# A change to a kernel

A Trainium2 kernel in raw Bass. Each change is traced through the code before it is run; then its result is given, and at the end why.

## The inputs

From the reference program:

~~~python
kernel_name = 'mk_adaln_d1_jaxref_r4_91c680'
~~~

The reference program's inputs, by name, type and shape:

~~~text
L0_attn_x: float32 [16, 512, 256]
L0_attn_Wq: float32 [512, 256]
L0_attn_Wkv_down: float32 [64, 256]
L0_attn_Wk_up: float32 [512, 64]
L0_attn_Wv_up: float32 [512, 64]
L0_attn_Wo: float32 [256, 512]
L0_ffn_Wr: float32 [256, 8]
L0_ffn_br: float32 [8]
L0_ffn_W1: float32 [8, 256, 1024]
L0_ffn_b1: float32 [8, 1024]
L0_ffn_W2: float32 [8, 1024, 256]
L0_ffn_b2: float32 [8, 256]
L0_ffn_gamma: float32 [256]
L0_ffn_beta: float32 [256]
L0_ffn_token_mask: int32 [4, 512]
L0_c: float32 [16, 256]
L0_wmod: float32 [256, 1536]
~~~

## The kernel

This version passes the check below. Parts that the changes do not touch are left out, as marked.

~~~python
import math
# ... lines 2 to 8 stand in the diff
NB, T, D = 16, 512, 256
H, R = 8, 64
KC = D // P
TC = T // P
NT = NB * T
NCH = NT // P
E, F = 8, 1024
CAP = -(-NT * 5 // (E * 4))
BLK = 256
SPARES = BLK
EPS = 1e-5
# ... lines 20 to 26 stand in the diff
class Stream:
    def __init__(self, sem, per, step, base):
        self.sem, self.per, self.step, self.base = sem, per, step, base
    def done(self, ins):
        ins.then_inc(self.sem, self.step)
    def wait(self, eng, b, k):
        value = b * (self.per * self.step) + (k + 1) * self.step + self.base
        if not isinstance(value, int) or value > self.base:
            eng.wait_ge(self.sem, value)
def start(eng, streams):
    for stream in streams:
        if stream.base:
            eng.sem_inc(stream.sem, stream.base)
# ... lines 40 to 43 left out
        self.sem, self.parity = sem, parity
    def done(self, ins):
        ins.then_inc(self.sem, 16)
    def wait(self, eng, b):
        eng.wait_ge(self.sem, b * 8 + (16 - 8 * self.parity))
class Chain:
    def __init__(self, eng, sem):
        self.eng, self.sem, self.n = eng, sem, 0
# ... lines 52 to 59 left out
def build_program(nc, ap, out):
    top = ExitStack()
    with top:
        def sb(name, shape, dt=F32, ctx=top):
            return ctx.enter_context(nc.sbuf_tensor(name, shape, dt))
        def sem(name, ctx=top):
            return ctx.enter_context(nc.semaphore(name))
        PS = top.enter_context(nc.psum_tensor("PS", [P, 8, 512], F32))
        h2_dram = nc.dram_tensor("h2_rows", [NT + SPARES, D + E], F32).ap()
        acc_dram = nc.dram_tensor("acc_rows", [NT + SPARES, D], F32).ap()
        mod_dram = nc.dram_tensor("mod_rows", [NB, 5, D], F32).ap()
        m = dict(PS=PS, h2_dram=h2_dram, acc_dram=acc_dram, mod_dram=mod_dram)
        m["X1"] = sb("X1", [P, NCH, D])
        m["IDENT"] = sb("IDENT", [P, P])
        m["LOGITS"] = sb("LOGITS", [P, NCH, E])
        m["SAME"], m["LOWER"] = sb("SAME", [P, P]), sb("LOWER", [P, P])
        for k, shape in (("RANK8", [P, E]), ("IOT", [P, P]), ("SPARE", [P, E * CAP // P]), ("TOK1", [P, 2, NCH]), ("ECOL", [P, 1]),
                         ("PIDX", [P, 1]), ("LOW8", [P, 1]), ("NEED", [P, BASE - 1]), ("NBLEV", [P, NBLV]),
                         ("LEVEL", [P, NDIG, BASE]), ("STEP", [P, NDIG, BASE]), ("MOVE", [P, NDIG, BASE])):
            m[k] = sb(k, shape)
        with ExitStack() as attn:
            def sba(name, shape, dt=F32):
                return sb(name, shape, dt, attn)
            for k, shape, dt in (
# ... lines 84 to 88 left out
                    ("SA", [P, KC, NB], F32), ("CA1", [P, KC, NB], F32),
                    ("K2", [P, 2, T], F32R), ("Q2", [P, H, T], F32R),
# ... lines 91 to 94 left out
        m["GBG"], m["s_gbg"] = sb("GBG", [P, NB, D]), sem("tgbg")
        m["INFO"], m["GATEp"] = sb("INFO", [1, 3 * E + 2], I32), sb("GATEp", [P, 7])
        m["s_w1"], m["s_w2"], m["s_b"] = Stream(sem("fw1"), 1, 16, 0), Stream(sem("fw2"), 1, 16, 0), sem("fb")
        with nc.Block() as block:
            with ExitStack() as kept:
                def sbk(name, shape, dt=F32):
                    return sb(name, shape, dt, kept)
                m["IDX"] = sbk("IDX", [P, E * CAP // P], U32)
# ... lines 103 to 111 left out
def attention(nc, ap, m, sem, sb):
    PS, IDENT, X1, LOGITS = m["PS"], m["IDENT"], m["X1"], m["LOGITS"]
    AH, AL, DH, DL, GH, GL, WR, BR = (m[k] for k in ("AH", "AL", "DH", "DL", "GH", "GL", "WR", "BR"))
    x_rows = ap["L0_attn_x"].rearrange("b (c p) n -> p (b c) n", p=P)
    NHI, NLO = sb("NHI", [P, KC, T], F32R), sb("NLO", [P, KC, T], F32R)
    MODB = sb("MODB", [P, 4, D])
    K1, K2 = sb("K1", [P, 2, T], F32R), m["K2"]
    V1, ONE = m["V1"], m["ONE"]
    Q1, Q2 = sb("Q1", [P, H, T], F32R), m["Q2"]
    NMAX, MROW = sb("NMAX", [P, 2, 2 * TC]), sb("MROW", [2 * TC, P], F32R)
    PF, SF = sb("PF", [P, 2 * TC, T]), sb("SF", [P, 2, 2, T])
    SPAN = (NB - 4) * TC * D
    def late(offset, *shape, rows=P):
        size = math.prod(shape)
        assert offset + size <= SPAN
        flat = X1[0:rows, 4 * TC:NCH, :].rearrange("p c n -> p (c n)")[:, offset:offset + size]
        if len(shape) == 2:
            return flat.rearrange("p (j n) -> p j n", j=shape[0])
        return flat
    WQ, WK, WD = late(0, H, D, rows=R), late(2048, H, R, rows=R), late(2560, D, rows=R)
    C, SG, ST = late(2816, D, rows=NB), late(3072, D, rows=NB), late(3328, KC, NB)
    DIFF, DIFM = late(3360, P).bitcast(I32), late(3488, P).bitcast(I32)
# ... lines 134 to 140 stand in the diff
    modt_ps = PS[:, 1, 0:4 * NB].rearrange("p (j b) -> p j b", j=4)
    wdt_ps = PS[:, 2, 0:KC * R].rearrange("p (k r) -> p k r", k=KC)
    def pair_ps(j):
        return PS[:, 3 * (j // 2), (j % 2) * D:(j % 2 + 1) * D]
    s_c, s_wmt, s_wa, s_wm, s_wo, s_gb, s_wr = (sem(x) for x in ("s_c", "s_wmt", "s_wa", "s_wm", "s_wo", "s_gb", "s_wr"))
    s_id, s_zero, s_const, s_keypad, s_pad, s_diff, s_mask = (sem(x) for x in ("s_id", "s_zero", "s_const", "s_keypad", "s_pad", "s_diff", "s_mask"))
# ... lines 147 to 151 left out
    XF, RDEN = sb("XF", [P, T]), sb("RDEN", [P, T // 32])
    XH, XL = sb("XH", [P, H // 2, T], F32R), sb("XL", [P, H // 2, T], F32R)
    XN1, H2 = sb("XN1", [P, TC, D]), sb("H2", [P, TC, D])
    LTF = sb("LTF", [P, T])
    YT = sb("YT", [P, 2, D])
    NF, H2T = sb("NF", [P, KC, T]), sb("H2T", [P, TC, KC, P])
# ... lines 158 to 162 left out
    def S(name, per, step=1, base=1):
        streams.append(Stream(sem(name), per, step, base))
# ... lines 165 to 180 left out
    s_mdma, m["s_h2out"] = S("mdma", H // 2, 16), S("h2out", 2, 16)
    s_h2out = m["s_h2out"]
    def st_bank(n):
        return PS[:, n % 2, :]
    def mx_bank(n):
        return PS[:, 2 + n % 2, :]
    def num_bank(p):
        return PS[:, 4 + p % 2, :]
# ... lines 189 to 218 left out
    def exists(b):
        return not isinstance(b, int) or 0 <= b < NB
    def job_bank(job):
        return PS[:, 6 + banks[job], :]
    def final(b):
        return isinstance(b, int) and b == NB - 1
    final_den, FINAL_PROJ = mx_bank(0), (0, 1, 3, 4)
    s_hmul2, s_hadd2 = sem("hmul2"), sem("hadd2")
    def proj_bank(b, job):
        return PS[:, FINAL_PROJ[job[1]], :] if final(b) else job_bank(job)
# ... lines 229 to 242 left out
    def batches(eng, body, first=3, looped=NB - 6):
# ... lines 244 to 249 left out
        for b in range(first + looped, NB + 2):
            body(b, b % 2)
    with nc.Block() as block:
        @block.sync
        def _(sp):
            def load_x(b, par, row):
                sp.dma_start(X1[:, bass.ds(row, TC), :], x_rows[:, bass.ds(row, TC), :]
                             ).then_inc(s_xin[par].sem, 16)
# ... lines 258 to 268 left out
            for j, name in enumerate(("L0_ffn_gamma", "L0_ffn_beta")):
                sp.dma_start(GB[:, j, :], ap[name].partition_broadcast(NB)).then_inc(s_gb, 16)
# ... lines 271 to 273 left out
            for row in range(NT, NT + SPARES, P):
                sp.dma_start(m["h2_dram"][row:row + P, :], ZERO).then_inc(s_out, 16)
                sp.dma_start(m["acc_dram"][row:row + P, :], ZERO[:, 0:D]).then_inc(s_out, 16)
            def body(b, par):
                if not (isinstance(b, int) and b == -2) and exists(b + 3):
                    row = snap(sp, (b + 3) * TC)
                    s_stat[0].wait(sp, b + 1, 2 * TC - 1)
                    load_x(b + 3, 1 - par, row)
                for n in range(UNITS):
# ... lines 283 to 297 left out
                    for _, pb in due((MOD_AT,), b, n):
                        row = snap(sp, pb)
                        s_gbb.wait(sp, pb - 1, TC - 1)
                        sp.dma_start(MODB[:, :, :], m["mod_dram"][bass.ds(row, 1), 0:4, :].rearrange("a j n -> (a j) n").partition_broadcast(P)
                                     ).then_inc(s_modin[(par - MOD_AT // UNITS) % 2].sem, 16)
            batches(sp, body)
        @block.gpsimd
        def _(pool):
            pool.memset(IDENT[:, :], 0.0).then_inc(s_id, 1)
            pool.wait_ge(s_id, 1)
            pool.affine_select(out=IDENT[:, :], in_=IDENT[:, :], compare_op=ALU.not_equal, fill=1.0, base=0,
                               pattern=[[-1, P]], channel_multiplier=1).then_inc(s_id, 1)
# ... lines 310 to 314 left out
            pool.iota(DIFF, pattern=[[1, P]], base=P, channel_multiplier=-1).then_inc(s_diff, 1)
# ... lines 316 to 318 left out
            def norm_scale(b):
# ... lines 320 to 322 left out
                cols, k, st = slice(0 if new else TC, 2 * TC if old else TC), scale_of(b), s_norm
                mean, var = MV[:, cols, 0], MV[:, cols, 1]
                v, y, t, nmr = (x[:, cols] for x in (NV, NY, NTMP, NB1))
                eps, half, one5, neg1 = (x[:, cols] for x in (EPSC, HALF, ONE5, NEG1))
# ... lines 327 to 363 left out
            def routing_constants():
                n = [0]
                def link(ins):
                    ins.then_inc(s_rc, 1)
                    n[0] += 1
                    pool.wait_ge(s_rc, n[0])
                f32 = dict(allow_small_or_imprecise_dtypes=True)
                RANK8, IOT, SPARE, TOK1, NEED, NBLEV = (m[x] for x in ("RANK8", "IOT", "SPARE", "TOK1", "NEED", "NBLEV"))
                LEVEL, STEP, MOVE = (m[x] for x in ("LEVEL", "STEP", "MOVE"))
                link(pool.iota(RANK8[:, :], pattern=[[-1, E]], base=E, channel_multiplier=0, **f32))
                link(pool.iota(ECOLI, pattern=[[0, 1]], base=0, channel_multiplier=1))
                link(pool.iota(m["PIDX"][:, :], pattern=[[0, 1]], base=0, channel_multiplier=1, **f32))
# ... lines 376 to 388 stand in the diff
                link(pool.tensor_tensor(COUNT, COUNT, SIGN, ALU.mult))
                link(pool.memset(MID2[:, :, 0:BY_DVE + 1], 0.0))
                for half in range(2):
                    link(pool.memset(MID2[:, half, BY_DVE + 1:], 0.5 * weight(NDIG // 2 * (half + 1) - 1)))
                link(pool.memset(NEED[:, 0:BY_DVE], float(CAP)))
                link(pool.memset(NEED[:, BY_DVE:], float(2 * CAP - NT)))
                for j, blocks in enumerate((0, 0, 2, 3, 4)):
                    link(pool.memset(NBLEV[:, j:j + 1], float(2 * blocks * BLK - NT)))
                for d in range(NDIG):
                    link(pool.tensor_scalar(STEP[:, d, :], SIGN, weight(d), None, ALU.mult))
                    link(pool.tensor_scalar(LEVEL[:, d, :], COUNT, weight(d), None, ALU.mult))
                for half in range(2):
                    rows = slice(NDIG // 2 * half, NDIG // 2 * (half + 1))
                    link(pool.tensor_tensor(LEVEL[:, rows, :], LEVEL[:, rows, :],
                                            MID2[:, half:half + 1, :].broadcast_to([P, NDIG // 2, BASE]), ALU.add))
# ... lines 404 to 407 left out
            def body(b, par):
                for n in range(UNITS):
# ... lines 410 to 420 left out
                    for job in [x for x in ORDER if x[0] == "n1t" and (at_slot(x) + LAG["n1t"]) % UNITS == n]:
                        idx, jb = job[1], b + job[2]
                        if exists(jb):
                            s_nhi.wait(pool, jb, idx)
                            s_q.wait(pool, jb - 1, 3)
                            s_nlo.done(pool.tensor_tensor(NLO[:, idx, :], NF[:, idx, :], NHI[:, idx, :].bitcast(F32),
                                                          ALU.subtract))
                    if n % 8 == (XH_AT + 1) % 8:
                        xb, p = unit(b, n - XH_AT - 1)
                        p = p // 8
                        if exists(xb) and not (final(xb) and p == H // 2 - 1):
                            s_xhi.wait(pool, xb, p)
                            s_proj.wait(pool, xb - 1, TC - 1)
                            s_xlo.done(pool.tensor_tensor(XL[:, p, :], XF[:, :], XH[:, p, :].bitcast(F32), ALU.subtract))
# ... lines 435 to 448 left out
            s_xn2.wait(pool, NB - 1, TC - 1)
            for c in range(TC):
                add_beta(NB - 1, c)
        @block.scalar
        def _(act):
# ... lines 454 to 456 left out
            for j in range(2):
                act.activation(DH[:, :, j * R:(j + 1) * R], wdt_ps, ACT.Copy).then_inc(s_aset, 1)
            act.activation(C[:, 0:1], C[:, 1:2], ACT.Exp)
            def body(b, par):
                for n in range(UNITS):
                    at = (b, n) if isinstance(b, int) else None
                    if at == (-1, 8):
                        act.wait_ge(s_pset, A_DONE)
                        for k in range(KC):
                            act.activation(AH[:, k, :], PS[:, 4 + k, :], ACT.Copy, scale=float(R) ** -0.5).then_inc(s_aset, 1)
                        act.wait_ge(s_dset, SA_DONE)
                    if at == (-1, 12):
                        act.wait_ge(s_pset, WOT_T)
                        for j in range(2):
                            act.activation(WOT[:, 2 * j:2 * j + 2, :], PS[:, 3 * j, :].rearrange("p (j n) -> p j n", j=2),
                                           ACT.Copy).then_inc(s_aset, 1)
                    if at == (-1, 13):
                        act.wait_ge(s_pset, G_DONE)
                        for j in range(2):
                            act.activation(GH[:, 2 * j:2 * j + 2, :], PS[:, 3 * j, :].rearrange("p (j n) -> p j n", j=2),
                                           ACT.Copy).then_inc(s_aset, 1)
                    if at == (-1, 26):
                        act.wait_ge(s_pset, MODS)
                        for j, raw in ((0, PS[0:NB, 1, 0:D]), (2, PS[0:NB, 1, D:2 * D]), (1, PS[0:NB, 0, 0:D]), (4, PS[0:NB, 0, D:2 * D])):
                            act.activation(MR[:, j, :], raw, ACT.Copy).then_inc(s_aset, 1)
# ... lines 482 to 486 left out
                    for job, odds in [(job, odds) for job in ORDER for odds, lag in ACTS.get(job[0], ()) if (at_slot(job) + lag) % UNITS == n]:
# ... lines 488 to 493 left out
                        jp = (par + off) % 2
                        if kind == "mrow":
                            s_mt.wait(act, jb, idx)
                            s_mdma.wait(act, jb, idx - 1)
                            s_mrow.done(act.activation(MROW[:, :], bank[0:2 * TC, 0:P], ACT.Copy))
                        elif kind == "q":
                            s_q.wait(act, jb, idx)
                            s_st.wait(act, jb - 1, 8 * idx + 7)
                            for odd in odds:
                                for half in range(2):
                                    s_qhi.done(act.activation(Q1[half * R:(half + 1) * R, 2 * idx + odd, :],
                                                              bank[odd * R:(odd + 1) * R, :], ACT.Copy))
                        elif kind == "lat":
                            s_lat.wait(act, jb, 0)
                            s_st.wait(act, jb - 2, UNITS - 1)
                            s_latc.done(act.activation(K1[0:R, jp, :], bank[0:R, :], ACT.Copy))
                            s_vt.wait(act, jb - 1, 0)
                            s_latc.done(act.activation(LTF[:, :], bank, ACT.Copy))
                            s_latc.wait(act, jb, 0)
                            s_latc.done(act.activation(K2[0:R, jp, :], K1[0:R, jp, :].bitcast(F32), ACT.Copy))
                        elif kind == "vt":
                            s_vt.wait(act, jb, 0)
                            s_pv.wait(act, jb - 2, TC * (H // 2) - 1)
                            s_v.done(act.activation(V1[:, jp, :, :],
                                                      bank.rearrange("p (c r) -> p c r", c=TC)[:, :, 0:R], ACT.Copy))
                        elif kind == "n1t":
                            s_n1t.wait(act, jb, idx)
                            s_nlo.wait(act, jb - 1, idx)
                            s_nf.done(act.activation(NF[:, idx, :], bank, ACT.Identity,
                                                     bias=m["SA"][:, idx, bass.ds(jb, 1)], scale=m["CA1"][:, idx, bass.ds(jb, 1)]))
# ... lines 524 to 541 left out
                    for c, pb in due(XN2_AT, b, n):
                        s_norm.wait(act, scale_of(pb + 1), NORM_OPS - 1)
                        s_h2out.wait(act, pb - 1, 1)
# ... lines 545 to 556 left out
        def _(dve):
# ... lines 558 to 642 left out
            def body(b, par):
                pb, pp, nb = b - 1, 1 - par, b + 2
                for n in range(UNITS):
# ... lines 646 to 719 left out
                    for c, nb in due([x - 2 * UNITS for x in STAT_AT], b, n) if at is None or b != -1 else [(c, 1) for c in range(TC) if n == 13]:
                        if c == 0:
                            s_xin[par].wait(dve, nb)
# ... lines 723 to 725 left out
        def _(pe):
# ... lines 727 to 770 left out
            def body(b, par):
                for n in range(UNITS):
# ... lines 773 to 800 left out
                    if exists(tb):
                        (p, odd, c), kp = split(u), (par + (n + 1) // UNITS) % 2
# ... lines 803 to 808 left out
                        keys = slice(c * P, (c + 1) * P)
# ... lines 810 to 812 left out
                    if exists(tb):
                        h, c, kp = u // TC, u % TC, (par + (n + AHEAD) // UNITS) % 2
# ... lines 815 to 819 left out
                    for job in JOBS.get(n, []):
# ... lines 821 to 826 left out
                        jp = (par + off) % 2
# ... lines 828 to 830 left out
                        elif kind == "q":
                            s_nhi.wait(pe, jb, KC - 1)
                            s_nlo.wait(pe, jb, KC - 1)
                            cols = slice(2 * idx * R, 2 * (idx + 1) * R)
                            for k in range(KC):
                                last = hi_lo_matmul(pe, bank, (AH[:, k, cols], AL[:, k, cols]),
# ... lines 837 to 877 left out
                    if n % 4 == PV_AT % 4:
                        tb, u = unit(b, n - PV_AT)
                        if exists(tb):
                            p, vp = u // 8, (par + (n - PV_AT) // UNITS) % 2
# ... lines 882 to 912 left out
def route(nc, ap, m, sem, sb, block):
    PS, IDENT, LOGITS = m["PS"], m["IDENT"], m["LOGITS"]
    NS = NCH // TC
    SLOTC = E * CAP // P
    RING = 8
    STEPS = 2 * NCH // RING
    FAR = 4.0 * NT
    EQ, OH1, OH2, L2 = (sb(x, [P, NCH, E]) for x in ("EQ", "OH1", "OH2", "L2"))
    KEY = sb("KEY", [P, TC, NS, E])
    M1, M2, I1, I2, EX, W1, W2, DEN = (sb(x, [P, NCH]) for x in ("M1", "M2", "I1", "I2", "EX", "W1", "W2", "DENr"))
    HI, LO, LOW, SGN, EQT, RANK, SEL, SCAN, DST, ZT = (
        sb(x, [P, T]) for x in ("HI", "LO", "LOW", "SGN", "EQT", "RANK", "SEL", "SCAN", "DST", "ZT"))
    SAME, LOWER, ONES, BEFORE = m["SAME"], m["LOWER"], sb("ONES", [P, P]), sb("BEFORE", [P, P])
    RANK8, IOT, SPARE, TOK1, ECOL, PIDX, LOW8 = (m[x] for x in ("RANK8", "IOT", "SPARE", "TOK1", "ECOL", "PIDX", "LOW8"))
    LEVEL, STEP, MOVE, NEED, NBLEV = (m[x] for x in ("LEVEL", "STEP", "MOVE", "NEED", "NBLEV"))
    CAND, CNTS, NEXTC = sb("CAND", [P, 2, BASE]), sb("CNTS", [P, BASE - 1]), sb("NEXTC", [P, BASE])
    PASS, DIG = sb("PASS", [P, BASE - 1]), sb("DIG", [P, 1])
# ... lines 930 to 971 stand in the diff
        pool.tensor_scalar(PICK[:, :], IOT[:, 0:E], PRIOR[:, 0:1], OVER[:, 0:1], ALU.is_equal, ALU.mult).then_inc(s_nbp, 1)
        pool.tensor_scalar(LASTB[:, :], BLOCKS[:, :], -1.0, None, ALU.add).then_inc(s_nbp, 1)
        pool.wait_ge(s_nbp, 3)
        for j, which in enumerate((PIDX, LASTB, FIRSTB)):
            pool.tensor_scalar(TABLE[:, j * E:(j + 1) * E], PICK[:, :], which[:, :], None, ALU.mult).then_inc(s_nbp, 1)
            pool.wait_ge(s_nbp, 4 + j)
        pool.tensor_scalar(TABLE[:, 3 * E:3 * E + 1], OVER[:, 0:1], 1.0, None, ALU.mult).then_inc(s_nbp, 1)
# ... lines 979 to 992 stand in the diff
        act.wait_ge(s_pool, POOL_CONSTS)
        act.activation(SGN[:, :], HI[:, :], ACT.Sign, bias=ONES[:, 0:1], accum_out=ASG[:, :]).then_inc(s_asg, 1)
        def blocks(d):
            if d == 1:
                act.wait_ge(s_nbt, 1)
                act.activation(TOTAL[:, :], asg_ps, ACT.Copy).then_inc(s_nba, 1)
            if d == 2:
                act.wait_ge(s_nbt, 2)
                act.activation(PRIOR[:, :], prior_ps, ACT.Copy, accum_out=FIRSTB[:, :]).then_inc(s_nba, 1)
                act.activation(JUNKB[:, :], OVER[:, :], ACT.Copy, accum_out=BLOCKS[:, :]).then_inc(s_nba, 1)
        for d in range(NDIG):
            if d % (NDIG // 2) == 0:
                act.wait_ge(s_split, 3 if d else 1)
            act.wait_ge(s_db, d + 1)
            for j in range(BY_DVE + 1, BASE):
                act.activation(JUNK[j - 1][:, :], (LOW if d >= NDIG // 2 else HI)[:, :], ACT.Sign, bias=CAND[:, d % 2, j:j + 1],
                               accum_out=CNTS[:, j - 1:j]).then_inc(s_cnta, 1)
# ... lines 1010 to 1022 stand in the diff
        sp.dma_start(m["B1R"][:, :], ap["L0_ffn_b1"].rearrange("e (f p) -> (e f) p", p=P)).then_inc(m["s_b"], 16)
        sp.dma_start(m["B2"][:, :, :], ap["L0_ffn_b2"].partition_broadcast(P)).then_inc(m["s_b"], 16)
        sp.dma_start(m["GBG"][:, :, :], m["mod_dram"][:, 4, :].partition_broadcast(P)).then_inc(m["s_gbg"], 16)
        sp.wait_ge(s_key, TC)
        rows = m["h2_dram"][0:NT, D:D + E].rearrange("(c q p) e -> q p c e", p=P, q=TC)
        for q in range(TC):
            sp.dma_start(rows[q], KEY[:, q, :, :]).then_inc(s_tab, 16)
        sp.wait_ge(s_info, 1)
# ... lines 1031 to 1037 left out
    def _(pe):
# ... lines 1039 to 1044 left out
        for d in range(NDIG):
            pe.wait_ge(s_cnt, BY_DVE * (d + 1))
            pe.wait_ge(s_cnta, (BASE - 1 - BY_DVE) * (d + 1))
            pe.matmul(cnt_ps, SAME[:, :], CNTS[:, :], start=True, stop=True).then_inc(s_sum, 1)
            if d == 1:
                pe.wait_ge(s_pool, BEFORE_AT)
# ... lines 1051 to 1057 left out
        pe.wait_ge(s_tot, 1)
        pe.matmul(tot_ps, SAME[:, :], CNT[:, 3:4], start=True, stop=True)
        pe.matmul(off_ps, LOWER[:, :], CNT[:, 2:3], start=True, stop=True).then_inc(s_sum, 1)
        pe.wait_ge(s_tot, 2)
        pe.matmul(off_ps, LOWER[:, :], CNT[:, 5:6], start=True, stop=True).then_inc(s_sum, 1)
        pe.wait_ge(s_tot, 3)
# ... lines 1064 to 1079 stand in the diff
        def link(ins):
            ins.then_inc(s_dve, 1)
            n[0] += 1
            dve.wait_ge(s_dve, n[0])
        rank8 = RANK8[:, :].unsqueeze(1).broadcast_to([P, NCH, E])
        link(dve.tensor_reduce(M1[:, :], LOGITS[:, :, :], AX.X, ALU.max))
        link(dve.tensor_tensor(EQ[:, :, :], LOGITS[:, :, :], by_expert(M1[:, :]), ALU.is_equal))
        link(dve.tensor_tensor(EQ[:, :, :], EQ[:, :, :], rank8, ALU.mult))
        link(dve.tensor_reduce(I1[:, :], EQ[:, :, :], AX.X, ALU.max))
        link(dve.tensor_tensor(OH1[:, :, :], rank8, by_expert(I1[:, :]), ALU.is_equal))
        link(dve.scalar_tensor_tensor(out=L2[:, :, :], in0=OH1[:, :, :], scalar=-3.0e38, in1=LOGITS[:, :, :],
                                      op0=ALU.mult, op1=ALU.add))
        link(dve.tensor_reduce(M2[:, :], L2[:, :, :], AX.X, ALU.max))
        link(dve.tensor_tensor(DEN[:, :], M2[:, :], M1[:, :], ALU.subtract))
        dve.sem_inc(s_dd, 1)
        link(dve.tensor_tensor(EQ[:, :, :], L2[:, :, :], by_expert(M2[:, :]), ALU.is_equal))
        link(dve.tensor_tensor(EQ[:, :, :], EQ[:, :, :], rank8, ALU.mult))
        link(dve.tensor_reduce(I2[:, :], EQ[:, :, :], AX.X, ALU.max))
        link(dve.tensor_tensor(OH2[:, :, :], rank8, by_expert(I2[:, :]), ALU.is_equal))
# ... lines 1099 to 1106 left out
        dve.wait_ge(s_pool, POOL_CONSTS)
# ... lines 1108 to 1111 left out
        m["s_h2out"].wait(dve, NB - 1, 1)
# ... lines 1113 to 1118 left out
        def digit(d):
            half, par, last = d // (NDIG // 2), d % 2, d % (NDIG // 2) == NDIG // 2 - 1
            dve.wait_ge(s_db, d + 1)
            for j in range(1, BY_DVE + 1):
                dve.tensor_scalar(JUNK[j - 1][:, :], (HI, LOW)[half][:, :], CAND[:, par, j:j + 1], None, ALU.is_ge, ALU.add,
                                  accum_out=CNTS[:, j - 1:j]).then_inc(s_cnt, 1)
            dve.tensor_tensor(NEXTC[:, :], CAND[:, par, :], MOVE[:, d, :], ALU.add).then_inc(s_ab, 1)
# ... lines 1126 to 1129 left out
            if d == 6:
                dve.wait_ge(s_nbt, 3)
                dve.tensor_copy(m["INFO"][:, :], table_ps[0:1, :]).then_inc(s_info, 1)
# ... lines 1133 to 1136 left out
            dve.scalar_tensor_tensor(out=CAND[:, 1 - par, :], in0=STEP[:, d, :], scalar=DIG[:, :], in1=NEXTC[:, :],
# ... lines 1138 to 1142 left out
        dve.scalar_tensor_tensor(out=LOW[:, :], in0=HI[:, :], scalar=CAND[:, NDIG // 2 % 2, 0:1], in1=LO[:, :], op0=ALU.subtract,
# ... lines 1144 to 1150 left out
        link(dve.tensor_scalar(EQT[:, :], LOW[:, :], thr, None, ALU.is_equal, ALU.add, accum_out=CNT[:, 2:3]))
# ... lines 1152 to 1155 left out
        link(dve.scalar_tensor_tensor(out=RANK[:, :], in0=SGN[:, :], scalar=FAR, in1=SCAN[:, :], op0=ALU.mult, op1=ALU.add))
        dve.wait_ge(s_sum, NDIG + 1)
        link(dve.tensor_scalar(CNT[:, 4:5], tot_ps, 0.5, float(CAP - NT // 2), ALU.mult, ALU.add))
        link(dve.tensor_tensor(CNT[:, 4:5], CNT[:, 4:5], off_ps, ALU.subtract))
# ... lines 1160 to 1164 left out
        link(dve.scalar_tensor_tensor(out=DST[:, :], in0=SCAN[:, :], scalar=CNT[:, 6:7], in1=SEL[:, :],
                                      op0=ALU.add, op1=ALU.mult))
# ... lines 1167 to 1169 left out
        def to_integers(j):
            link(dve.tensor_scalar(DI[:, j, :], D12[:, j, :], float(BIG), None, ALU.add))
# ... lines 1172 to 1174 left out
        def to_floats(j):
            dve.wait_ge(s_dv, 4 * j + 2)
            dve.tensor_copy(AF[:, j, :], AI[:, j, :]).then_inc(s_dv, 1)
            dve.tensor_copy(BF[:, j, :], BI[:, j, :]).then_inc(s_dv, 1)
            dve.wait_ge(s_dv, 4 * j + 4)
        def second(j):
            if j == 0:
                link(dve.tensor_tensor(EQ[:, :, :], by_tok, by_expert(D12[:, 0, :]), ALU.is_equal))
            elif j == 1:
                link(dve.scalar_tensor_tensor(out=EQ[:, :, :], in0=EQ[:, :, :], scalar=float(BIG), in1=by_tok,
# ... lines 1185 to 1189 left out
            elif j == 4:
                to_places(1)
            elif j == 5:
                to_floats(1)
        link(dve.tensor_reduce(D12[:, 0, :], by_tok, AX.X, ALU.min))
# ... lines 1195 to 1215 stand in the diff
        streams.append(Stream(sem(name), per, step, base))
        return streams[-1]
    FC, BT = F // P, BLK // P
    x = {}
    for k, per in (("w1h", 2), ("w2h", 1), ("w1l", 2), ("w2l", 1)):
# ... lines 1221 to 1223 left out
    x["gx"], x["sc"], x["tok"] = S("fgx", 1, 16 * BT, 0), S("fsc", BT, 16, 0), S("ftok", 4)
# ... lines 1225 to 1227 left out
    m["xs"], m["xstreams"], m["s_init"], m["s_idx"] = x, streams, sem("finit"), sem("fidx")
# ... lines 1229 to 1233 left out
def half_of_inner(j):
    return slice(j * (F // 2), (j + 1) * (F // 2))
def high_weights_1(act, m, a):
    m["s_w1"].wait(act, a, 0)
    for j in range(2):
        cols = half_of_inner(j)
        m["xs"]["w1h"].done(act.activation(m["W1H"][:, :, cols], m["W1F"][:, :, cols], ACT.Copy))
def high_weights_2(act, m, a):
    m["s_w2"].wait(act, a, 0)
    m["xs"]["w2h"].done(act.activation(m["W2H"][:, :, :], m["W2F"][:, :, :], ACT.Copy))
def low_weights_1(dve, m, a, j):
    cols = half_of_inner(j)
    m["xs"]["w1h"].wait(dve, a, j)
    m["xs"]["w1l"].done(dve.tensor_tensor(m["W1L"][:, :, cols], m["W1F"][:, :, cols], m["W1H"][:, :, cols].bitcast(F32), ALU.subtract))
# ... lines 1248 to 1252 left out
def first_scatter(pool, m):
    start(pool, m["xstreams"])
    s_init = m["s_init"]
    for k in ("TOKP", "TOKG", "TOKS", "TOKN"):
        pool.iota(m[k][:, :].bitcast(I32), pattern=[[P, BLK // P]], base=NT, channel_multiplier=1).then_inc(s_init, 1)
    pool.memset(m["YS"][:, :, :], 0.0).then_inc(s_init, 1)
    pool.memset(m["GATEp"][:, :], 0.0).then_inc(s_init, 1)
    pool.memset(m["NOUGHT"][:, :], 0).then_inc(s_init, 1)
    pool.wait_ge(s_init, 7)
    scatter(pool, m)
def experts(nc, ap, m, sem, sb, block):
    PS, IDENT, IDX, INFO = m["PS"], m["IDENT"], m["IDX"], m["INFO"]
# ... lines 1265 to 1278 left out
    s_w1h, s_w2h, s_w1l, s_w2l, s_gx, s_sc, s_tok = (m["xs"][x] for x in ("w1h", "w2h", "w1l", "w2l", "gx", "sc", "tok"))
# ... lines 1280 to 1282 left out
    xt_bank = PS[:, 0, :]
    xt = xt_bank.rearrange("p (k n) -> p k n", k=KC)
    def h_bank(f):
        return PS[:, 1 + f % 4, 0:BLK]
    def y_bank(t):
        return PS[:, 5 + t, 0:D]
# ... lines 1289 to 1313 left out
    def _(pool):
# ... lines 1315 to 1324 left out
        def block(e, a, g, k):
# ... lines 1326 to 1329 left out
            s_tok.done(pool.tensor_copy(TOKN[:, :], IDX[:, bass.ds(e * (CAP // P) + k * BT, BT)]))
# ... lines 1331 to 1340 left out
        m["s_h2out"].wait(pool, NB - 1, 1)
        def first(e, a, g):
            pool.wait_ge(m["s_idx"], 1)
        each(pool, first, block, block)
        total = pool.value_load(INFO[0:1, 3 * E + 1:3 * E + 2], min_val=2, max_val=E * MAXB)
        for late in range(2):
            g = total + late
# ... lines 1348 to 1355 left out
    def _(act):
# ... lines 1357 to 1363 left out
        act.activation(B1[:, :], xt_bank[:, 0:E * FC], ACT.Copy).then_inc(s_b1, 1)
# ... lines 1365 to 1422 left out
    def _(pe):
# ... lines 1424 to 1430 left out
        def mm1(g, f):
            s_gelu.wait(pe, g, f - 4)
            cols = slice(f * P, (f + 1) * P)
# ... lines 1434 to 1471 left out
def last_norm(nc, out, m, sem, sb, block):
    X1, PS, GBG, s_gbg = m["X1"], m["PS"], m["GBG"], m["s_gbg"]
    GROUPS = (2, 4, 4, 4, 2)
    FIRST = [sum(GROUPS[:j]) * TC for j in range(len(GROUPS) + 1)]
    STEPS, VAR_DONE, PAIRS, BANKS = 10, 6, NCH // 2, 8
    A = sb("A", [P, NCH, D])
    S6 = sb("S6", [P, NCH, 6])
    VAR, DEL, SUM, Y, TMP, NMR = (sb(x, [P, NCH]) for x in ("VAR", "DELt", "SUMt", "Yr", "TMP", "NMR"))
    GATE, HALF = sb("GATEt", [P, NB]), sb("HALFt", [P, NCH])
    s_half = sem("thalf")
    s_in, s_first = [sem(f"tin{b}") for b in range(NB)], [sem(f"tfirst{c}") for c in range(TC)]
# ... lines 1483 to 1490 left out
    def _(sp):
# ... lines 1492 to 1502 left out
        sp.wait_ge(s_out, 16 * NB)
    @block.vector
    def _(dve):
# ... lines 1506 to 1513 left out
        def step(j, k):
            cols = slice(FIRST[j], FIRST[j + 1])
# ... lines 1516 to 1520 left out
            elif k == 1:
                dve.tensor_tensor(d, mean_e, mean_o, ALU.subtract).then_inc(s_step, 1)
            elif k == 2:
                dve.wait_ge(s_step, STEPS * j + 1)
                dve.scalar_tensor_tensor(out=v, in0=m2_o, scalar=1.0 / D, in1=t, op0=ALU.mult, op1=ALU.add).then_inc(s_step, 1)
            elif k == 3:
                dve.wait_ge(s_step, STEPS * j + 3)
# ... lines 1528 to 1530 left out
            elif k == 5:
                dve.wait_ge(s_step, STEPS * j + 4)
# ... lines 1533 to 1536 left out
            elif k == 7:
                dve.wait_ge(s_step, STEPS * j + 7)
                dve.scalar_tensor_tensor(out=t, in0=t, scalar=-0.5, in1=v, op0=ALU.mult, op1=ALU.mult).then_inc(s_step, 1)
            elif k == 8:
                dve.wait_ge(s_step, STEPS * j + 8)
                dve.scalar_tensor_tensor(out=y, in0=t, scalar=1.5, in1=y, op0=ALU.add, op1=ALU.mult).then_inc(s_step, 1)
            elif k == 9:
                dve.wait_ge(s_step, STEPS * j + 9)
                dve.scalar_tensor_tensor(out=nmr, in0=s, scalar=-0.5, in1=y, op0=ALU.mult, op1=ALU.mult).then_inc(s_step, 1)
        def scale(q):
            dve.wait_ge(s_xn, 2 * q + 2)
            dve.tensor_tensor(A[:, 2 * q:2 * q + 2, :], pair_bank(q).rearrange("p (c n) -> p c n", c=2),
                              GBG[:, 2 * q // TC:2 * q // TC + 1, :].broadcast_to([P, 2, D]), ALU.mult).then_inc(s_mul, 1)
        dve.wait_ge(s_gbg, 16)
        for j in range(len(GROUPS) + 2):
# ... lines 1552 to 1555 left out
            early, late = slots * 3 // 8, slots - slots * 11 // 16
# ... lines 1557 to 1572 left out
    def _(act):
        for j in range(len(GROUPS)):
            act.wait_ge(s_step, STEPS * (j + 1))
            for c in range(FIRST[j], FIRST[j + 1]):
                if c % 2 == 0 and c // 2 >= BANKS:
                    act.wait_ge(s_mul, c // 2 - BANKS + 1)
                act.activation(pair_bank(c // 2)[:, c % 2 * D:(c % 2 + 1) * D], A[:, c, :], ACT.Identity,
                               scale=Y[:, c:c + 1], bias=NMR[:, c:c + 1]).then_inc(s_xn, 1)
    @block.gpsimd
    def _(pool):
        pool.memset(HALF[:, :], -0.5).then_inc(s_half, 1)
        pool.wait_ge(s_half, 1)
        def power(j):
            cols = slice(FIRST[j], FIRST[j + 1])
            pool.wait_ge(s_step, STEPS * j + VAR_DONE)
            pool.tensor_tensor(Y[:, cols], VAR[:, cols], HALF[:, cols], ALU.pow).then_inc(s_pow, 1)
# ... lines 1589 to 1609 left out
~~~

## The check

Each version is built for the chip and then run in the instruction-level simulator with its race detector on. The run must end, and the outputs must be finite and agree with the reference within bounds. A version can fail by a data race, a semaphore race, a deadlock, NaN or inf, wrong values, a read of memory that it has not written, or a refusal by the build. The simulator fills memory that was never written with NaN and refuses most reads of bytes that still belong to an earlier tile.

## Change 1, to the kernel above

~~~diff
--- before.py
+++ after.py
@@ -2,7 +2,7 @@
 from contextlib import ExitStack
 import concourse.bass as bass
 from concourse import mybir
-F32, F32R = mybir.dt.float32, mybir.dt.float32r
+F32, F32R, F16 = mybir.dt.float32, mybir.dt.float32r, mybir.dt.float16
 U32, I32 = mybir.dt.uint32, mybir.dt.int32
 ALU, ACT, AX = mybir.AluOpType, mybir.ActivationFunctionType, mybir.AxisListType
 P = 128
@@ -20,7 +20,7 @@
 UNITS = H * TC
 BIG = 127 * P
 NDIG, HALF_BITS, BASE, BY_DVE = 10, 15, 8, 4
-MID, AT_MID = NT // 2, 3.0 * NT / 4
+QUART = NT // 4
 NBLV = CAP // BLK
 def weight(d):
     return float(BASE ** (NDIG // 2 - 1 - d % (NDIG // 2)) << (HALF_BITS if d < NDIG // 2 else 0))
@@ -134,7 +134,7 @@
     WM, WO, WV = late(3616, KC, 6 * D), late(6688, KC, H * R), late(7712, H // 2, R)
     WOT, GB, MR = late(8224, H // 2, D), late(9248, 2, D, rows=NB), late(9760, 5, D, rows=NB)
     MA = late(11040, 2, D, rows=NB)
-    ZTOK, SIGN, COUNT, MID2 = late(11552, 2 * NCH), late(11680, BASE), late(11688, BASE), late(11696, 2, BASE)
+    SIGN, COUNT, MID2 = late(11680, BASE), late(11688, BASE), late(11696, 2, BASE)
     ECOLI = late(11712, 1).bitcast(I32)
     ZERO = MODB[:, :, :].rearrange("p j n -> p (j n)")[:, 0:D + E]
     silu_ps = PS[:, 0, 0:KC * NB].rearrange("p (k b) -> p k b", k=KC)
@@ -376,13 +376,11 @@
                 link(pool.tensor_scalar(m["LOW8"][:, :], m["PIDX"][:, :], float(E), None, ALU.is_lt))
                 link(pool.iota(IOT[:, :], pattern=[[1, P]], base=0, channel_multiplier=0, **f32))
                 link(pool.iota(SPARE[:, :].rearrange("p (k t) -> p k t", t=SPARES // P), pattern=[[0, E * CAP // SPARES], [P, SPARES // P]],
-                               base=NT + 1 - MID, channel_multiplier=1, **f32))
+                               base=NT, channel_multiplier=1, **f32))
                 for j in range(2):
-                    link(pool.iota(TOK1[:, j, :].rearrange("p (a b) -> p a b", a=TC), pattern=[[P, TC], [TC * P, NCH // TC]], base=1 - MID,
-                                   channel_multiplier=1, **f32))
-                tok = TOK1[:, :, :].rearrange("p j n -> p (j n)")
-                link(pool.tensor_scalar(ZTOK, tok, 0.0, AT_MID, ALU.is_equal, ALU.mult))
-                link(pool.tensor_tensor(tok, tok, ZTOK, ALU.add))
+                    for k in range(4):
+                        link(pool.iota(TOK1[:, j, :].rearrange("p (a k b) -> p k a b", a=TC, k=4)[:, k, :, :], pattern=[[P, TC], [TC * P, NB // 4]],
+                                       base=1 if k % 2 else -QUART, channel_multiplier=1, **f32))
                 link(pool.memset(SIGN[:, 0:BY_DVE + 1], 1.0))
                 link(pool.memset(SIGN[:, BY_DVE + 1:], -1.0))
                 link(pool.iota(COUNT, pattern=[[1, BASE]], base=0, channel_multiplier=0, **f32))
@@ -930,42 +928,48 @@
     CNT, SUMS = sb("CNT", [P, 8]), sb("SUMS", [P, 2])
     D12 = sb("D12", [P, 2, NCH])
     DI, AI, BI = (sb(x, [P, 2, NCH], U32) for x in ("DI", "AI", "BI"))
-    AF, BF = sb("AF", [P, 2, NCH]), sb("BF", [P, 2, NCH])
+    AF, BF = sb("AF", [P, 2, NCH], F16), sb("BF", [P, 2, NCH], F16)
     with ExitStack() as digits:
         BITS = digits.enter_context(nc.sbuf_tensor("BITS", [P, 2, T], U32))
         JUNK = [digits.enter_context(nc.sbuf_tensor(f"JUNK{j}", [P, T], F32)) for j in range(BASE - 1)]
-    OB, OE, OA = sb("OB", [P, 2, RING, P], F32R), sb("OE", [P, 2, RING, SLOTC]), sb("OA", [P, 2, RING, SLOTC], F32R)
-    RPOOL = 5
-    ZP = sb("ZP", [P, P])
-    LF, LM = sb("LF", [P, SLOTC]), sb("LM", [P, SLOTC])
+    OB, OE, OA = (sb(x, [P, 2, w, RING], F16) for x, w in (("OB", P), ("OE", SLOTC), ("OA", SLOTC)))
+    NUMB, TOK16 = sb("NUMB", [P, P, RING], F16), sb("TOK16", [P, 2 * NCH], F16)
+    sb("SPACE", [P, 3 * T])
+    ZP = sb("ZP", [P, P], F16)
+    LW, LP, LBASE = sb("LW", [P, 2, SLOTC]), sb("LP", [P, 2, SLOTC]), sb("LBASE", [P, 2, SLOTC])
     ASG, TOTAL, OVER, PRIOR, FIRSTB, BLOCKS, LASTB = (
         sb(x, [P, w]) for x, w in (("ASG", 1), ("TOTAL", 1), ("OVER", NBLV), ("PRIOR", NBLV), ("FIRSTB", 1), ("BLOCKS", 1), ("LASTB", 1)))
     JUNKB, PICK, TABLE = sb("JUNKB", [P, NBLV]), sb("PICK", [P, E]), sb("TABLE", [P, 3 * E + 2])
     s_pool, s_dve, s_exp, s_key, s_tab = (sem(x) for x in ("s_rpool", "s_rdve", "s_rexp", "s_rkey", "s_rtab"))
     s_kt, s_sum, s_cnt, s_tot, s_dt = (sem(x) for x in ("s_rkt", "s_rsum", "s_rcnt", "s_rtot", "s_rdt"))
-    s_ob, s_oa, s_oe, s_oact, s_mm, s_list, s_dd = (sem(x) for x in ("s_rob", "s_roa", "s_roe", "s_roact", "s_rmm", "s_rlist", "s_rdd"))
+    s_ob, s_oa, s_oe, s_mm, s_list = (sem(x) for x in ("s_rob", "s_roa", "s_roe", "s_rmm", "s_rlist"))
+    s_dd = sem("s_rdd")
     s_cnta, s_split, s_db, s_ab, s_info, s_sgn = (sem(x) for x in ("s_rcnta", "s_rsplit", "s_rdb", "s_rab", "s_rinfo", "s_rsgn"))
     s_asg, s_nbp, s_nba, s_nbt, s_iot, s_dv = (sem(x) for x in ("s_rasg", "s_rnbp", "s_rnba", "s_rnbt", "s_riot", "s_rdv"))
-    ZEROS, BEFORE_AT, POOL_CONSTS = 3, 5, 5
+    ZEROS, BEFORE_AT, POOL_CONSTS = 3, 5, 7
     m["s_tab"] = s_tab
     kt_ps = PS[:, 0, :]
     cnt_ps, off_ps, tot_ps = PS[:, 1, 0:BASE - 1], PS[:, 2, 0:1], PS[:, 3, 0:1]
     dt_ps = PS[:, 4, :]
-    list_ps, iot_ps = PS[:, 5, 0:SLOTC], PS[:, 7, 0:P]
+    lists = PS[:, 5:8:2, 0:SLOTC]
+    list_ps = [PS[:, 5 + 2 * h, 0:SLOTC] for h in range(2)]
     asg_ps, prior_ps, table_ps = PS[:, 6, 0:1], PS[:, 6, 8:8 + NBLV], PS[:, 6, 16:16 + 3 * E + 2]
-    af, bf, tok = (x[:, :, :].rearrange("p j n -> p (j n)") for x in (AF, BF, TOK1))
+    af, bf = (x[:, :, :].rearrange("p j n -> p (j n)") for x in (AF, BF))
     def by_expert(x):
         return x.unsqueeze(2).broadcast_to([P, NCH, E])
     @block.gpsimd
     def _(pool):
         pool.memset(ONES[:, :], 1.0).then_inc(s_pool, 1)
         pool.memset(ZT[:, :], 0.0).then_inc(s_pool, 1)
+        m["s_h2out"].wait(pool, NB - 1, 1)
         pool.memset(ZP[:, :], 0.0).then_inc(s_pool, 1)
         pool.wait_ge(s_pool, ZEROS)
         pool.memset(BEFORE[:, :], 1.0).then_inc(s_pool, 1)
         pool.wait_ge(s_pool, ZEROS + 1)
         pool.affine_select(out=BEFORE[:, :], in_=BEFORE[:, :], compare_op=ALU.is_gt, fill=0.0, base=0,
                            pattern=[[1, P]], channel_multiplier=-1).then_inc(s_pool, 1)
+        for h in range(2):
+            pool.tensor_scalar(LBASE[:, h, :], SPARE[:, :], -1.0, float(QUART * (1 + 2 * h)), ALU.mult, ALU.add).then_inc(s_pool, 1)
         pool.wait_ge(s_nba, 1)
         pool.tensor_scalar(OVER[:, :], NBLEV[:, :], TOTAL[:, :], LOW8[:, :], ALU.is_lt, ALU.mult).then_inc(s_nbp, 1)
         pool.wait_ge(s_nba, 3)
@@ -979,14 +983,8 @@
         pool.wait_ge(s_nbp, 7)
         pool.tensor_scalar(TABLE[:, 3 * E + 1:3 * E + 2], BLOCKS[:, :], 1.0, None, ALU.mult).then_inc(s_nbp, 1)
         first_scatter(pool, m)
-        for j in range(STEPS):
-            pool.wait_ge(s_oe, j + 1)
-            pool.tensor_tensor(OA[:, j % 2, 0:RPOOL, :], OE[:, j % 2, 0:RPOOL, :],
-                               tok[:, j * RING:j * RING + RPOOL].unsqueeze(2).broadcast_to([P, RPOOL, SLOTC]),
-                               ALU.mult).then_inc(s_oa, 1)
     @block.scalar
     def _(act):
-        act.activation(iot_ps, IOT[:, :], ACT.Copy).then_inc(s_iot, 1)
         act.wait_ge(s_dd, 1)
         act.activation(EX[:, :], DEN[:, :], ACT.Exp).then_inc(s_exp, 1)
         act.wait_ge(s_split, 1)
@@ -1010,13 +1008,11 @@
             blocks(d)
         act.wait_ge(s_ab, 2 * NDIG + 2)
         act.activation(SGN[:, :], LOW[:, :], ACT.Sign, bias=CAND[:, NDIG % 2, 0:1], scale=-1.0, accum_out=CNT[:, 1:2]).then_inc(s_sgn, 1)
+        m["s_h2out"].wait(act, NB - 1, 1)
+        act.activation(NUMB[:, :, :], IOT[:, :].unsqueeze(2).broadcast_to([P, P, RING]), ACT.Copy).then_inc(s_iot, 1)
+        act.activation(TOK16[:, :], TOK1[:, :, :].rearrange("p j n -> p (j n)"), ACT.Copy).then_inc(s_iot, 1)
         high_weights_1(act, m, 0)
         high_weights_2(act, m, 0)
-        for j in range(STEPS):
-            act.wait_ge(s_oe, j + 1)
-            for r in range(RPOOL, RING):
-                act.activation(OA[:, j % 2, r, :], OE[:, j % 2, r, :], ACT.Copy,
-                               scale=tok[:, j * RING + r:j * RING + r + 1]).then_inc(s_oact, 1)
         m["s_h2out"].wait(act, NB - 1, 1)
     @block.sync
     def _(sp):
@@ -1064,16 +1060,17 @@
         for q in range(TC):
             last = pe.transpose(dt_ps[:, q * P:(q + 1) * P], DST[:, q * P:(q + 1) * P], IDENT[:, :])
         last.then_inc(s_dt, 1)
-        for par in range(2):
-            pe.matmul(list_ps, ZP[:, :], ZP[:, 0:SLOTC], start=(par == 0), stop=False).then_inc(s_mm, 1)
+        for h in range(2):
+            pe.matmul(list_ps[h], ZP[:, :], ZP[:, 0:SLOTC], start=True, stop=False).then_inc(s_mm, 1)
         for j in range(STEPS):
             pe.wait_ge(s_ob, j + 1)
             pe.wait_ge(s_oa, j + 1)
-            pe.wait_ge(s_oact, (RING - RPOOL) * (j + 1))
             for r in range(RING):
-                last = pe.matmul(list_ps, OB[:, j % 2, r, :], OA[:, j % 2, r, :], start=False, stop=False)
+                last = pe.matmul(list_ps[j % 2], OB[:, j % 2, :, r], OA[:, j % 2, :, r], start=False, stop=False)
             last.then_inc(s_mm, 1)
-        pe.matmul(list_ps, ZP[:, :], ZP[:, 0:SLOTC], start=False, stop=True).then_inc(s_list, 1)
+        for h in range(2):
+            last = pe.matmul(list_ps[h], ZP[:, :], ZP[:, 0:SLOTC], start=False, stop=True)
+        last.then_inc(s_list, 1)
     @block.vector
     def _(dve):
         n = [0]
@@ -1195,21 +1192,26 @@
         to_integers(0)
         to_places(0)
         to_floats(0)
-        dve.wait_ge(s_iot, 1)
+        dve.wait_ge(s_iot, 2)
         for j in range(STEPS):
+            cols = slice(j * RING, (j + 1) * RING)
             dve.wait_ge(s_mm, j + 1)
-            dve.tensor_tensor(OE[:, j % 2, :, :], iot_ps[:, 0:SLOTC].unsqueeze(1).broadcast_to([P, RING, SLOTC]),
-                              af[:, j * RING:(j + 1) * RING].unsqueeze(2).broadcast_to([P, RING, SLOTC]), ALU.is_equal).then_inc(s_oe, 1)
-            dve.tensor_tensor(OB[:, j % 2, :, :], iot_ps.unsqueeze(1).broadcast_to([P, RING, P]),
-                              bf[:, j * RING:(j + 1) * RING].unsqueeze(2).broadcast_to([P, RING, P]), ALU.is_equal).then_inc(s_ob, 1)
+            dve.tensor_tensor(OE[:, j % 2, :, :], NUMB[:, 0:SLOTC, :], af[:, cols].unsqueeze(1).broadcast_to([P, SLOTC, RING]),
+                              ALU.is_equal).then_inc(s_oe, 1)
+            dve.tensor_tensor(OB[:, j % 2, :, :], NUMB[:, :, :], bf[:, cols].unsqueeze(1).broadcast_to([P, P, RING]),
+                              ALU.is_equal).then_inc(s_ob, 1)
+            dve.wait_ge(s_oe, j + 1)
+            dve.tensor_tensor(OA[:, j % 2, :, :], OE[:, j % 2, :, :], TOK16[:, cols].unsqueeze(1).broadcast_to([P, SLOTC, RING]),
+                              ALU.mult).then_inc(s_oa, 1)
             second(j)
         low_weights_1(dve, m, 0, 0)
         dve.wait_ge(s_list, 1)
-        link(dve.scalar_tensor_tensor(out=LF[:, :], in0=list_ps, scalar=0.0, in1=SPARE[:, :], op0=ALU.is_equal, op1=ALU.mult))
-        link(dve.tensor_scalar(LM[:, :], list_ps, AT_MID, -AT_MID, ALU.is_equal, ALU.mult))
-        link(dve.tensor_tensor(LF[:, :], LF[:, :], LM[:, :], ALU.add))
-        dve.scalar_tensor_tensor(out=m["IDX"][:, :], in0=list_ps, scalar=float(MID - 1), in1=LF[:, :], op0=ALU.add,
-                                 op1=ALU.add).then_inc(m["s_idx"], 1)
+        dve.tensor_scalar(LW[:, :, :], lists, 0.0, None, ALU.is_gt)
+        link(dve.scalar_tensor_tensor(out=LP[:, :, :], in0=lists, scalar=0.0, in1=LBASE[:, :, :], op0=ALU.not_equal, op1=ALU.mult))
+        link(dve.tensor_tensor(LP[:, :, :], LP[:, :, :], LW[:, :, :], ALU.subtract))
+        link(dve.tensor_tensor(LP[:, :, :], lists, LP[:, :, :], ALU.add))
+        link(dve.tensor_tensor(LP[:, 0, :], LP[:, 0, :], LP[:, 1, :], ALU.add))
+        dve.tensor_tensor(m["IDX"][:, :], LP[:, 0, :], SPARE[:, :], ALU.add).then_inc(m["s_idx"], 1)
 def expert_tiles(m, sem, sb):
     streams = []
     def S(name, per, step=1, base=1):
~~~

### Trace

**1. The diff, hunk by hunk.**
- Header: the name F16 is added. `MID, AT_MID` become `QUART = NT // 4` = 2048.
- Attention scratch: ZTOK goes.
- Pool constants: SPARE's base is `NT`. TOK1 is written by eight iotas instead of two, and the two ZTOK operations go.
- Route allocations: AF, BF, OB, OE, OA and ZP are F16. NUMB, TOK16, SPACE, LW, LP and LBASE are new; LF and LM go; s_oact goes. POOL_CONSTS is 7. The lists use PSUM banks 5 and 7, and iot_ps (bank 7) goes.
- Pool: a wait on h2out before ZP, two LBASE operations, and the OA loop removed.
- ACT: iot_ps removed, NUMB and TOK16 written after the digits, and the OA loop removed.
- PE: two lists chosen by `j % 2`, with the s_oact wait dropped.
- DVE: OE, OB and OA are all built here, and IDX comes from a new decode.

**2. Token encoding.** NCH = 64, TC = 4, NB = 16, so TOK1's 64 columns are (a, k, b) with sizes 4, 4, 4. Chunk (a, 4k+b) holds token `2048k + 512b + 128a + p`. The iota gives `512b + 128a + p + base`, with base -2048 for even k and 1 for odd k. The values are -2048..-1 and 1..2048. All are exact in fp16 and none is zero. The output view steps 16 and 1 elements, matching pattern sizes 4 and 4.

**3. Does each value reach the right list?** RING = 8 and STEPS = 2*64/8 = 16. Step 0 covers columns 0..7, k = 0,1. Step 1 covers 8..15, k = 2,3. Step 2 covers a = 1, k = 0,1. Step 15 covers k = 2,3. So `list_ps[j % 2]` gives h = k // 2. For a token in h, the decode is `v + QUART*(1+2h) - SPARE - (v>0) + SPARE`. With k = 0 that is v + 2048, and with k = 3 it is v - 1 + 6144, both the token. An empty slot in both lists gives SPARE, which starts at 8192. The arithmetic closes, provided that the lists begin at zero.

**4. Semaphores of the ring.** PE posts s_mm twice before the loop, then once per step. DVE at step j waits for j+1. At j = 2 that is 3, met only after step 0's matmuls have read slot 0. At j = 15 it is 16, met after step 13. OE precedes OA by `dve.wait_ge(s_oe, j + 1)`, and PE waits for s_ob and s_oa at j+1. The removed s_oact increments go together with their wait. s_iot gets two increments from ACT, and DVE waits for 2. ACT does not wait for the ring before those writes. No cycle.

**5. Pool constants.** The increments are ONES, ZT, ZP (3), BEFORE (4), affine_select (5) and LBASE twice (7). PE's `BEFORE_AT` of 5 still falls at affine_select. ACT and DVE wait for 7. The h2out wait concerns attention's DMAs, which do not wait for route. No circular wait appears.

**6. Decode on DVE.** LW's write has no increment. Is its read covered? The LP operation between them is linked, and DVE waits for it. The Trainium skill says that one intervening DVE operation or a semaphore removes the stale read (VectorE page), and that the queue is strict FIFO (PSUM page). Both are present here. LP's later uses are all linked. PSUM is read as fp32, with one PSUM input per instruction. That closes.

**7. Does the new layout still keep early-written tensors off the JUNK bytes?** The `digits` ExitStack closes before OB is allocated, so OB and its successors reuse BITS and JUNK bytes.
- BITS: 2*512*4 = 4096 bytes. JUNK: 7*2048 = 14336. The region is [0, 18432), with JUNK[6] at [16384, 18432).
- Before: OB 2*8*128*4 = 8192; SLOTC = 8*1280/128 = 80, so OE and OA are 5120 each. The sum is 18432. ZP began exactly past JUNK[6].
- After: OB 4096, OE 2560, OA 2560, NUMB 128*8*2 = 2048, TOK16 256: sum 11520. `sb("SPACE", [P, 3 * T])` adds 6144: 17664.
- ZP: [17664, 17920), inside JUNK[6]. LW is [17920, 18560), LP begins at 18560, and LBASE begins at 19200.

All sizes are multiples of 64 bytes, so small alignment padding does not change the result.

**8. Who writes and reads those bytes?** Pool writes ZP first: `pool.memset(ZP[:, :], 0.0)`. ACT waits for `s_pool` at POOL_CONSTS = 7, then runs the digit loop. For j = 5, 6, 7 it writes `JUNK[j - 1][:, :]`, so JUNK[6] is written at every d. ZP's zeros are therefore overwritten in every digit. No later write restores ZP. LW also overlaps, but DVE writes it long after the digits, and LBASE lies outside.

**9. Is this a race or a stale value?** Memset before ACT is ordered by s_pool. ACT before PE is ordered by `pe.wait_ge(s_cnta, (BASE - 1 - BY_DVE) * (d + 1))`, at d = 9 a wait for all 30 increments. PE reads ZP only afterwards. Every pair is ordered, and the bytes are initialized. This closes as no race.

**10. What PE reads.** ZP covers JUNK[6] elements 320..383, fp32 Sign results, mostly ±1.0 = 0x3F800000 or 0xBF800000. Read as fp16 pairs they are 0 and ±1.875. `pe.matmul(list_ps[h], ZP[:, :], ZP[:, 0:SLOTC], start=True...)` gives, at odd row and odd column, a sum of 128 products of ±3.515625, not zero. On the diagonal it is 450 when no sign is zero. The closing matmul with `start=False` adds it again. Both lists then hold nonzero junk. `ALU.not_equal` fires in both and LBASE is added twice, so about a quarter of the IDX entries can be wrong. They can even be negative before conversion to U32. The values are finite.

**11. Other overlays.** NUMB at [9216, 11264) and TOK16 at [11264, 11520) lie over JUNK[2] and JUNK[3], which DVE writes. ACT writes them after `act.wait_ge(s_ab, 2 * NDIG + 2)`. The s_ab increments include DVE's `NEXTC` operations, which follow each digit's JUNK writes. The remaining s_ab increments stand in omitted lines, but step 8 does not depend on them. Total size falls from 20608 to 20352 bytes (AF and BF counted), so space is no concern.

**12. Weighing.** The encoding, ring counts and bank split hold. The certain fault is ZP inside JUNK[6]: SPACE falls 768 bytes short, and the zero operand becomes sign bits on every schedule. Tokens are gathered and scattered through wrong indices, giving finite wrong outputs. An out-of-bounds index is a possible earlier symptom, since the handling of such indices stands in omitted lines. The forecast is wrong values.

Verdict before the run: it gives wrong values (chance of passing: 12 in 100).

### Result

The version read memory that it had not written, or went out of bounds.

~~~text
RuntimeError: Attempt to read data for sbuf tensor INFO (id: 68) accessed memory that's potentially conflicting with
  - GL (line 64, 
~~~

## Trying a fix

The message, cut after "GL (line 64,", reports a read of INFO on bytes still held by attention's GL. DVE first writes INFO at `d == 6`, posting s_info. The change removed Pool's ring; its last `pool.wait_ge(s_oe, j + 1)`, at 16, came after that copy. Pool now leaves `first_scatter` for experts with no such wait; `each(pool, first, block, block)`, whose body is left out, likely reads INFO before `first` waits for s_idx. Pool needs an order after the copy. Waiting for all STEPS increments of s_oe also keeps the former entry point; s_info alone would admit Pool earlier. ACT and SP keep later waits. Separately, steps 7 to 10 hold: ZP must leave JUNK[6]. Placing late-written LW and LP before it and padding 1408 floats gives 11520+1280+5632 = 18432.

~~~diff
--- before.py
+++ after.py
@@ -935,7 +935,8 @@
     OB, OE, OA = (sb(x, [P, 2, w, RING], F16) for x, w in (("OB", P), ("OE", SLOTC), ("OA", SLOTC)))
     NUMB, TOK16 = sb("NUMB", [P, P, RING], F16), sb("TOK16", [P, 2 * NCH], F16)
-    sb("SPACE", [P, 3 * T])
+    LW, LP = sb("LW", [P, 2, SLOTC]), sb("LP", [P, 2, SLOTC])
+    sb("SPACE", [P, 11 * P])
     ZP = sb("ZP", [P, P], F16)
-    LW, LP, LBASE = sb("LW", [P, 2, SLOTC]), sb("LP", [P, 2, SLOTC]), sb("LBASE", [P, 2, SLOTC])
+    LBASE = sb("LBASE", [P, 2, SLOTC])
     ASG, TOTAL, OVER, PRIOR, FIRSTB, BLOCKS, LASTB = (
         sb(x, [P, w]) for x, w in (("ASG", 1), ("TOTAL", 1), ("OVER", NBLV), ("PRIOR", NBLV), ("FIRSTB", 1), ("BLOCKS", 1), ("LASTB", 1)))
@@ -984,4 +985,5 @@
         pool.tensor_scalar(TABLE[:, 3 * E + 1:3 * E + 2], BLOCKS[:, :], 1.0, None, ALU.mult).then_inc(s_nbp, 1)
         first_scatter(pool, m)
+        pool.wait_ge(s_oe, STEPS)
     @block.scalar
     def _(act):
~~~

Pool enters experts only after all 16 OE increments, hence after INFO's copy. The wait adds no cycle visible in print: the ring no longer takes anything from Pool, and the scatter setup precedes it. ZP now starts at 18432, past JUNK[6], and the total with AF and BF is 19840 bytes, below the earlier 20608. LW and LP are written after the digits. Left-out overlays or a further hidden fault remain the risk. Chance of passing: 77 in 100.

The patched version failed with a semaphore race.

~~~text
SemaphoreRace: DVE (I-11142) waits for semaphore $171 fw1h >= 2, which can be met by Pool (I-10490) (incremented it to 1), Activation (I-10582) (incremented it to 2) and also by Activation (I-10582) (incremented it to 2), Activation (I-10583) (incremented it to 3): on hardware the wait may pass after either.
~~~

### A second try, on top of the first

The run stops on another report: the INFO read is no longer reported, and a second loss from the same removed ring shows, so the first patch fell short. Stream fw1h has base 1. Pool's `start` adds it in `first_scatter`, and `high_weights_1` adds two from ACT. DVE's wait for half 0 asks for 2, so Pool plus ACT I-10582, or both ACT increments, can meet it. Formerly Pool's s_oa led through PE and s_mm to DVE, and by s_oe to ACT. Now nothing puts Pool's increment before DVE's wait. DVE must follow `start` before its ring; the seven s_init increments come after it in Pool's order, so waiting for 7 suffices without another semaphore, and s_ob passes that order to PE. ACT regains its former s_oe order before experts, protecting likely waits in left-out lines.

~~~diff
--- before.py
+++ after.py
@@ -1016,4 +1016,5 @@
         high_weights_1(act, m, 0)
         high_weights_2(act, m, 0)
+        act.wait_ge(s_oe, STEPS)
         m["s_h2out"].wait(act, NB - 1, 1)
     @block.sync
@@ -1196,4 +1197,5 @@
         to_floats(0)
         dve.wait_ge(s_iot, 2)
+        dve.wait_ge(m["s_init"], 7)
         for j in range(STEPS):
             cols = slice(j * RING, (j + 1) * RING)
~~~

Pool's base increment now precedes DVE's wait, so fw1h can reach 2 only with ACT's first half. The same holds for fw2h and, through s_ob and s_oe, for streams that PE and ACT use later. No cycle appears: s_init is posted before Pool waits for s_oe, and ACT posts both high weights before its own wait. No space is added. A hidden ordering or value fault in left-out expert code remains possible. Chance of passing: 80 in 100.

The patched version passed the check.

The run confirms the patches together, not the ZP hunk or ACT's wait alone; nothing was run on a chip. They cure the faults but over-order: Pool waits for all 16 OE steps where a wait for INFO's copy would order the reported read, giving up its early entry to the experts. Whether left-out expert lines need more than that copy cannot be seen in print. ACT's wait guards guessed, left-out lines. "DVE must follow `start` before its ring" asks too much for the reported fault: a wait just before `low_weights_1(dve, m, 0, 0)` would also precede the fw1h wait.

## Why change 1 failed

What protected the INFO read before was the deleted Pool loop: DVE issues OE after the digits. Without it, Pool's last printed waits in route are `pool.wait_ge(s_nbp, 7)` and `s_init` at 7 in `first_scatter`, both fed by Pool itself. ACT still waits for `s_ab` at 22, past DVE's `d == 6`.

The rule that a read of an earlier tensor's bytes is refused comes from the stated check. The Trainium skill's overview says that engines synchronize only through semaphores, so if Pool is the reader a chip could load old GL bytes as block counts (not run).

The second fault has its own rule. For a wait for at least a count, an increment that the wait did not count, but that is large enough to complete the count in place of one it counted, is safe only if it is ordered after the wait, or after each increment that the wait counted and that is not itself ordered before the wait. Pool's base and ACT's second half were ordered neither way against each other, and Pool's base was not ordered before DVE's wait, so either could complete the count.

The trace in hindsight. Step 4 was incomplete. Its sentence "The removed s_oact increments go together with their wait" is true, but it never asked what the two deleted `s_oe` waits ordered besides OA. Step 5 listed Pool's changes without following Pool past `first_scatter`. The printed `def first(e, a, g)` waits for `s_idx` only once it is called, and Pool value-loads INFO.

The ZP overlap of steps 7 and 8 is sound arithmetic: 17664 < 18432. The patched version lacks it, with LW, LP and the padding in front of ZP. Steps 9 and 10 likely drew the wrong result from it: ZP's bytes were last written as `JUNK[6]`, so the checker would likely refuse PE's read before any values were compared (no run tested this). Step 12 then called ZP the certain fault and forecast wrong values, but the run stopped at the INFO read, which it had not considered.

Step 4 also missed that the deleted loop had ordered Pool's `start(pool, m["xstreams"])` before DVE's first wait on the w1h stream. In the patched version DVE's wait for `s_init` at 7 does so.

To carry over. When a change deletes an engine's loop, list every wait and every increment in it and find what each one ordered for later code, such as reads of a small table written by another engine into reused space, or a semaphore's base count. When a tensor overlays scratch written after it, expect the checker to refuse the read before values are compared.
